# A change to a kernel

A Trainium2 kernel in raw Bass. Each change is traced through the code before it is run; then its result is given, and at the end why.

## The inputs

The reference program's inputs, by name, type and shape:

~~~text
x: float32 [32, 32, 256]
ctx_512: float32 [32, 257, 128]
L0_xattn_Wq: float32 [256, 256]
L0_xattn_bq: float32 [256]
L0_xattn_Wk: float32 [128, 256]
L0_xattn_bk: float32 [256]
L0_xattn_Wv: float32 [128, 256]
L0_xattn_bv: float32 [256]
L0_xattn_Wo: float32 [256, 256]
L0_xattn_bo: float32 [256]
L0_attn_gain: float32 []
L0_attn_w_q: float32 [256, 256]
L0_attn_w_k: float32 [256, 256]
L0_attn_w_v: float32 [256, 256]
L0_attn_w_o: float32 [256, 256]
L0_ffn_gate_w: float32 [8, 256]
L0_ffn_beta: float32 [8]
L0_ffn_gate_proj_w: float32 [8, 256, 512]
L0_ffn_up_proj_w: float32 [8, 256, 512]
L0_ffn_down_proj_w: float32 [8, 512, 256]
L0_ffn_shared_gate_w: float32 [1, 256, 512]
L0_ffn_shared_up_w: float32 [1, 256, 512]
L0_ffn_shared_down_w: float32 [1, 512, 256]
~~~

## The kernel

This version passes the check below. Parts that the changes do not touch are left out, as marked.

~~~python
import concourse.bass as bass
from concourse import mybir
from contextlib import ExitStack
F32 = mybir.dt.float32
F32R = mybir.dt.float32r
F16 = mybir.dt.float16
I32 = mybir.dt.int32
U32 = mybir.dt.uint32
ALU = mybir.AluOpType
ACT = mybir.ActivationFunctionType
AX = mybir.AxisListType
B, S, E = 32, 32, 256
LK, C = 257, 128
H, D = 16, 16
NE, M = 8, 512
P = 128
TOK = B * S
NT = TOK // P
SPT = P // S
G = 4
UW = 65
VP = 66
WW = 264
WD = WW + 16
TILES = (2 * TOK + NE * (P - 1)) // P
LN_EPS = 1e-5
# ... lines 27 to 33 stand in the diff
RW = E + 8
NR = 7
NV = 6
W4T = 3
def perceiver_kernel(nc, a, out, xs_dram, u_dram):
    ctx = ExitStack()
    with ctx:
        def sb(name, shape, dt=F32, stack=ctx):
            return stack.enter_context(nc.sbuf_tensor(name, shape, dt))
        def sem(name):
            return ctx.enter_context(nc.semaphore(name))
        quad = ctx.enter_context(nc.psum_tensor("quad", [P, 4, 512], F32))
        bank = [quad[:, i, :] for i in range(4)] + [ctx.enter_context(nc.psum_tensor(f"bank{i}", [P, 512], F32)) for i in range(4, 8)]
        ident = sb("ident", [P, P])
        ident16 = sb("ident16", [P, P], F16)
        head_mask = sb("head_mask", [P, 8, 16])
        tri = sb("tri", [P, P])
        far_f = [sb(f"far_f{i}", [P, P]) for i in range(2)]
        far = [sb(f"far{i}", [P, P], F16) for i in range(2)]
        ones = sb("ones", [P, P])
# ... lines 54 to 56 left out
        shift_c = sb("shift_c", [P, 1])
        pad_row = sb("pad_row", [P, RW])
        acc = sb("acc", [P, NT, E])
# ... lines 60 to 63 left out
        wk = sb("wk", [P, E])
        wv = sb("wv", [P, E])
        wo = sb("wo", [P, 2, E])
        bqkv = sb("bqkv", [P, 3, 2])
# ... lines 68 to 74 stand in the diff
        xnT = sb("xnT", [P, 2, TOK], F32, st)
        x = sb("x", [P, NT, E], F32, st)
# ... lines 77 to 88 stand in the diff
        prob = [sb(f"prob{i}", [P, G, LK], F32, sa) for i in range(4)]
        cTs = sb("cT", [P, 8 * LK], F32, sa)
        cT = [cTs[:, 4 * LK * i:4 * LK * (i + 1)].rearrange("p (b n) -> p b n", b=4) for i in range(2)]
        oT = cTs[:, 0:2 * TOK].rearrange("p (h n) -> p h n", h=2)
        qm = [sb(f"qm{i}", [P, 2, 4, S, 4], F32, sa) for i in range(2)]
        kT = [sb(f"kT{i}", [P, 2, LK], F32, sa) for i in range(3)]
        v_hi = [sb(f"v_hi{i}", [P, 2, G, VP], F16, sa) for i in range(NV)]
        v_lo = [sb(f"v_lo{i}", [P, 2, G, VP], F16, sa) for i in range(NV)]
        negmax = [sb(f"negmax{i}", [P, G], F32, sa) for i in range(4)]
        p16 = [sb(f"p16{i}", [P, 2, 2, 2, 256], F16, sa) for i in range(2)]
        pT = [sb(f"pT{i}", [P, 2, 8, P], F16, sa) for i in range(3)]
        un = [sb(f"un{i}", [P, WW], F32, sa) for i in range(4)]
        wide = [sb(f"wide{i}", [P, 4 * WD], F32, sa) for i in range(2)]
        den = [sb(f"den{i}", [P, G, 4], F32, sa) for i in range(2)]
        cat = [sb(f"cat{i}", [P, E], F32, sa) for i in range(2)]
        ccT = [sb(f"ccT{i}", [P, 2, P], F32, sa) for i in range(2)]
        clT = sb("clT", [P, B], F32, sa)
        clb = sb("clb", [P, B, S], F32, sa)
        bo_f = sb("bo_f", [P, E], F32, sa)
        wss = sb("wss", [P, 4, 2], F32, sa)
        wsc = sb("wsc", [P, 4, 2], F32, sa)
        sa.close()
        sc = ExitStack()
        wdn = sb("wdn", [P, NE, 4, E], F32, sc)
# ... lines 113 to 121 left out
        lg = sb("lg", [P, NT, NE], F32, sc)
        sel = sb("sel", [P, NT, NE], F32, sc)
# ... lines 124 to 126 left out
        oh = sb("oh", [P, 2, NT, NE], F32, sc)
        both = sb("both", [P, NT, NE], F32, sc)
        tmp = sb("tmp", [P, 2, NT, NE], F32, sc)
        gate = sb("gate", [P, 2, NT], F32, sc)
        before = sb("before", [P, NE, NT + 1], F32, sc)
        cz = sb("cz", [P, NE, NT + 1], F32, sc)
        cm = sb("cm", [P, NE, NT + 1], F32, sc)
        slot = sb("slot", [P, NT, NE], F32, sc)
        cmpk = sb("cmpk", [P, NE, 8], F32, sc)
        ntile = sb("ntile", [P, NE], F32, sc)
        tend = sb("tend", [P, NE + 1], F32, sc)
        cmpj = sb("cmpj", [P, 24, NE], F32, sc)
# ... lines 139 to 143 left out
        wgu = sb("wgu", [P, NE, 2, 2, M], F32, sc)
# ... lines 145 to 156 left out
        def s_(names):
            return [sem(n) for n in names.split()]
        ld_x, ld_w, ld_m, ld_b, ld_s, ld_e, ld_d, xs_pad = s_("ld_x ld_w ld_m ld_b ld_s ld_e ld_d xs_pad")
# ... lines 160 to 166 stand in the diff
        id_ok, mask_ok, id16_ok, cl_ok, v_ones = s_("id_ok mask_ok id16_ok cl_ok v_ones")
        ln1_stat, ln1_dev = s_("ln1_stat ln1_dev")
        w4_sq, w4_rt, w4_n, w4_ps, w4_ok = s_("w4_sq w4_rt w4_n w4_ps w4_ok")
        LNT_ps, lnt_out, Q_ps, qm_ok = s_("LNT_ps lnt_out Q_ps qm_ok")
        K0_ps, K1_ps, k0_out, k1_out, V_ps, v_his, v_los = s_("K0_ps K1_ps k0_out k1_out V_ps v_his v_los")
        S_ps, mx, exps, p_his, p_los, p_last = s_("S_ps mx exps p_his p_los p_last")
        U_ps, u_out = s_("U_ps u_out")
        turned = s_("turned0 turned1 turned2")
        un_out = s_("un_out0 un_out1 un_out2 un_out3")
        wide_in = s_("wide_in0 wide_in1")
# ... lines 177 to 184 stand in the diff
        stored = sem("stored")
        wh_g, wh_u, wl_g, wl_u, xh_ok, yr_out = s_("wh_g wh_u wl_g wl_u xh_ok yr_out")
        N_BIAS = 3
# ... lines 188 to 199 left out
        def pair(p):
            return slice(2 * p * P, (2 * p + 2) * P)
        def qk_bank(t):
            return bank[(0, 1, 2, 0, 5, 6, 6, 7)[t]]
        def vt_bank(p):
# ... lines 205 to 210 stand in the diff
                def context(g):
                    sp.dma_start(cT[g % 2][:, :, :], a["ctxT"][g]).then_inc(ld_c[g % 2], 16)
                sp.dma_start(x[:, 0:1, :], x_rows[:, 0:1, :]).then_inc(ld_x0, 16)
# ... lines 214 to 221 left out
                sp.dma_start(clT[:, :], a["clT"]).then_inc(ld_g, 16)
                sp.dma_start(gwT[:, :, :], a["gwT"]).then_inc(ld_g, 16)
# ... lines 224 to 237 left out
                for n in range(B):
                    t, j = divmod(n, 4)
                    if n + 1 < B:
# ... lines 241 to 251 left out
                sp.dma_start(sgu[:, 0, :, :], a["L0_ffn_shared_gate_w"].rearrange("a (k p) m -> p (a k) m", p=P)).then_inc(ld_s, 16)
                sp.dma_start(sgu[:, 1, :, :], a["L0_ffn_shared_up_w"].rearrange("a (k p) m -> p (a k) m", p=P)).then_inc(ld_s, 16)
                sp.dma_start(sdn[:, :, :], a["L0_ffn_shared_down_w"].rearrange("a (k p) n -> p (a k) n", p=P)).then_inc(ld_s, 16)
                sp.wait_ge(pool_k, 3)
                sp.dma_start(xs_dram.rearrange("(j p) e -> p j e", p=P),
                             pad_row[:, :].rearrange("p (a e) -> p a e", a=1).to_broadcast([P, TILES, RW])).then_inc(xs_pad, 16)
                for e in range(NE):
                    sp.dma_start(wgu[:, e, 0, :, :], a["L0_ffn_gate_proj_w"][e].rearrange("(k p) m -> p k m", p=P)).then_inc(ld_e, 16)
                    sp.dma_start(wgu[:, e, 1, :, :], a["L0_ffn_up_proj_w"][e].rearrange("(k p) m -> p k m", p=P)).then_inc(ld_e, 16)
                sp.wait_ge(W2_ps, NT)
                for e in range(NE):
# ... lines 263 to 265 left out
                for t in range(NT):
                    sp.wait_ge(y_out, t + 1)
                    sp.dma_start(out_rows[:, t, :], acc[:, t, :]).then_inc(stored, 16)
                    if t == NT // 2:
                        sp.wait_ge(scat, 16 * 2 * NT)
# ... lines 271 to 280 left out
            def _(pool):
                links = [0]
                def link(ins):
                    links[0] += 1
                    ins.then_inc(pool_c, 1)
                    pool.wait_ge(pool_c, links[0])
                link(pool.memset(ident[:, :], 0.0))
                pool.affine_select(out=ident[:, :], in_=ident[:, :], compare_op=ALU.not_equal, fill=1.0,
# ... lines 289 to 293 left out
                link(pool.affine_select(out=head_mask[:, :, :], in_=head_mask[:, :, :], compare_op=ALU.is_ge, fill=0.0,
                                        base=15, pattern=[[16, 8], [0, 16]], channel_multiplier=-1))
                pool.tensor_tensor(out=mask4[:, :], in0=head_mask[:, 0:4, 0], in1=head_mask[:, 4:8, 0], op=ALU.add).then_inc(mask_ok, 1)
# ... lines 297 to 305 stand in the diff
                pool.dma_start(bo[:, :], a["L0_xattn_bo"].partition_broadcast(P)).then_inc(ld_b, 16)
                pool.dma_start(beta[:, :], a["L0_ffn_beta"].partition_broadcast(P)).then_inc(ld_b, 16)
                pool.dma_start(gain[:, :], a["L0_attn_gain"].partition_broadcast(P)).then_inc(ld_b, 16)
# ... lines 309 to 312 left out
                def split(n, h):
# ... lines 314 to 317 left out
                    pool.tensor_scalar(out=p16[n % 2][:, h, 0, :, :], in0=prob[n % 4][:, h2, 0:256], scalar1=1.0, scalar2=0.0,
                                       op0=ALU.mult, op1=ALU.add).then_inc(p_his, 1)
                    pool.wait_ge(p_his, 2 * n + h + 1)
                    pool.tensor_tensor(out=p16[n % 2][:, h, 1, :, :], in0=prob[n % 4][:, h2, 0:256], in1=p16[n % 2][:, h, 0, :, :],
                                       op=ALU.subtract).then_inc(p_los, 1)
                def bias(t):
                    pool.wait_ge(ln_rows, t + 1)
                    pool.tensor_tensor(out=x[:, t, :], in0=x[:, t, :], in1=bo_f[:, :], op=ALU.add).then_inc(res_bias, 1)
                def far_factor(i, step):
# ... lines 327 to 329 left out
                    elif step < 5:
                        link(pool.affine_select(out=head, in_=head, compare_op=ALU.not_equal, fill=(1.0, FAR)[i], base=-S * (step - 1),
                                                pattern=[[-1, 8], [0, 16]], channel_multiplier=1))
                    elif step < 9:
                        link(pool.affine_select(out=far_f[i][:, :], in_=far_f[i][:, :], compare_op=ALU.not_equal, fill=(1.0, -FAR)[i],
                                                base=-(S * (step - 5) + 8), pattern=[[0, P]], channel_multiplier=1))
                    else:
                        pool.tensor_copy(far[i][:, :], far_f[i][:, :]).then_inc(far_ok, 1)
                for n in range(B):
# ... lines 339 to 342 left out
                    pool.tensor_copy(un[j][:, 4 * UW:WW], prob[n % 4][:, :, 256:257].rearrange("p g a -> p (g a)")).then_inc(p_last, 1)
                    if n == 3:
                        pool.wait_ge(ld_g, 32)
                        pool.tensor_copy(clb[:, :, :], clT[:, :].rearrange("p (b a) -> p b a", a=1).to_broadcast([P, B, S])).then_inc(cl_ok, 1)
                    if n in (8, 9):
                        pool.wait_ge(w4_rt, 1)
                        for w in (2 * n - 16, 2 * n - 15):
                            for o in range(2):
                                pool.tensor_scalar(out=wraw[:, w, o, :], in0=wraw[:, w, o, :], scalar1=wsc[:, w, o:o + 1], scalar2=1.0,
                                                   op0=ALU.mult, op1=ALU.mult).then_inc(w4_n, 1)
# ... lines 353 to 360 left out
                pool.wait_ge(slot_ok, 1)
                pool.wait_ge(xs_pad, 16)
                pool.wait_ge(info_ok, 1)
                for t in range(NT):
                    for r in range(2):
                        pool.indirect_dma_start(xs_dram, bass.IndirectOffsetOnAxis(ap=sl_i[:, r, t:t + 1], axis=0),
                                                xrows[:, t, :], None).then_inc(scat, 16)
# ... lines 368 to 374 left out
            def _(act):
                def copy(o, i):
                    return act.activation(o, i, ACT.Copy)
# ... lines 378 to 381 left out
                def n2_out_(p):
                    act.wait_ge(N2_ps, p + 1)
                    copy(xnT[:, :, pair(p)], bank[6][:, :].rearrange("p (k n) -> p k n", k=2)).then_inc(n2_out, 1)
                def n3_out_(p):
                    act.wait_ge(N3_ps, p + 1)
                    copy(xnT[:, :, pair(p)], bank[2 + p % 2][:, :].rearrange("p (k n) -> p k n", k=2)).then_inc(n3_out, 1)
                def qk_out_(t):
                    act.wait_ge(QK_ps, t + 1)
                    wait(act, ss_ok, t - 1)
                    act.activation(sq[t % 2][:, :], qk_bank(t)[:, :], ACT.Square).then_inc(sq_ok, 1)
                    copy(qk[:, t, :], qk_bank(t)[:, :]).then_inc(qk_out, 1)
# ... lines 393 to 398 stand in the diff
                    act.activation(rn[:, tiles, :], ss[:, tiles, :], ACT.Sqrt).then_inc(rt_ok, 1)
                def weights_(t):
                    act.wait_ge(SB_ps, t + 1)
                    if t == 0:
                        act.wait_ge(p_los, 2 * B)
                        act.wait_ge(p_last, B)
                    elif t >= 4:
                        act.wait_ge(OB_ps, t - 3)
                    act.activation(prob[t % 4][:, :, 0:256], quad[:, :, 0:256], ACT.Exp, bias=shift_c[:, 0:1]).then_inc(exb, 1)
# ... lines 408 to 414 left out
                def v_hi_(m):
                    act.wait_ge(V_ps, m + 1)
                    wait(act, U_ps, m - NV + 1)
                    copy(v_hi[m % NV][:, :, :, 0:64].rearrange("p t g d -> p (t g) d"), bank[5][:, :].rearrange("p (n d) -> p n d", d=64)).then_inc(v_his, 1)
                def lnt_out_(t):
                    act.wait_ge(LNT_ps, t + 1)
                    copy(xnT[:, :, t * P:(t + 1) * P], bank[4][:, 0:2 * P].rearrange("p (k n) -> p k n", k=2)).then_inc(lnt_out, 1)
                def cc_out_(t):
                    act.wait_ge(CC_ps, t + 1)
                    copy(ccT[t % 2][:, :, :], bank[4][:, 0:2 * P].rearrange("p (k n) -> p k n", k=2)).then_inc(cc_out, 1)
                def exp_(m, h):
# ... lines 426 to 429 left out
                    for g in (2 * h, 2 * h + 1):
                        act.activation(prob[m % 4][:, g, :], quad[:, g, 0:LK], ACT.Exp, bias=negmax[m % 4][:, g:g + 1]).then_inc(exps, 1)
                def u_out_(n):
                    act.wait_ge(U_ps, n + 1)
                    wait(act, un_out[n % 4], 16 * (n // 4))
                    copy(un[n % 4][:, 0:4 * UW], bank[7][:, 0:4 * UW]).then_inc(u_out, 1)
# ... lines 436 to 459 left out
                for n in range(B - 3):
# ... lines 461 to 463 left out
                    if n + 4 < B:
# ... lines 465 to 467 left out
                    if n + 4 < B:
                        k_out(n + 4, 1)
                    exp_(n + 3, 1)
                    if n + 4 < B:
# ... lines 472 to 485 left out
                    if t in (W4T, W4T + 1) and j < 2:
                        i = 2 * (t - W4T) + j
                        act.wait_ge(w4_ps, i + 1)
                        copy(w4T[:, i % 2, 2 * (i // 2):2 * (i // 2) + 2, :], bank[4][:, :].rearrange("p (w o) -> p w o", w=2)).then_inc(w4_ok, 1)
                    if n == B - 5:
# ... lines 491 to 496 left out
                u_out_(B - 3)
                qk_out_(2)
                u_out_(B - 2)
# ... lines 500 to 505 left out
                u_out_(B - 1)
                weights_(0)
                qk_out_(5)
                weights_(1)
# ... lines 510 to 532 stand in the diff
                    wait(act, hid_ok, q - 1)
                    act.activation(sg[s][:, :], bank[2 * s][:, :], ACT.Silu).then_inc(silu_ok, 1)
                def hidden(q):
                    act.wait_ge(HT_ps, q + 1)
                    wait(act, Y_ps, q - 1)
                    copy(hT[q % 2][:, :, :], bank[5][:, :].rearrange("p (k n) -> p k n", k=4)).then_inc(ht_out, 1)
                def high(k):
                    e = act.value_load(te_i[0:1, k:k + 1], min_val=0, max_val=NE - 1)
                    if k > 0:
                        act.wait_ge(GU_ps, NT + k - 1)
                    for n in range(2):
                        copy(wh[k % 2][:, n, :, :], wgu[:, bass.ds(e, 1), n, :, :].rearrange("p a k m -> p (a k) m")).then_inc((wh_g, wh_u)[n], 1)
# ... lines 545 to 552 left out
                for q in range(NT - 1):
                    silu(q + 1)
                    hidden(q)
                    if q == NT - 3:
                        act.wait_ge(te_ok, 1)
                        act.wait_ge(ld_e, 16 * 2 * NE)
                        high(0)
                    if q == 0:
                        act.wait_ge(gl_ok, 1)
                        act.activation(gate[:, :, :], gate[:, :, :], ACT.Exp, scale=-1.0).then_inc(ge_ok, 1)
# ... lines 563 to 572 left out
            def _(dve):
                links = [0]
                def link(ins):
                    links[0] += 1
                    ins.then_inc(dve_c, 1)
                    dve.wait_ge(dve_c, links[0])
                def tt(o, i0, i1, op):
                    return dve.tensor_tensor(out=o, in0=i0, in1=i1, op=op)
# ... lines 581 to 587 left out
                def first_norm(i, span):
                    dve.wait_ge(ln1_dev, i + 1)
                    link(dve.reciprocal(ln_rs[:, span], ln_rs[:, span]))
                def masked_q(t):
                    dve.wait_ge(Q_ps, t + 1)
                    wait(dve, S_ps, 8 * (t - 1))
                    for f in range(2):
                        dve.scalar_tensor_tensor(out=qm[t % 2][:, f, :, :, :].rearrange("p b q h -> p (b q) h"),
# ... lines 596 to 598 left out
                                                 op0=ALU.add, op1=ALU.mult).then_inc(qm_ok, 1)
                def v_lo_(m):
                    dve.wait_ge(v_his, m + 1)
                    tt(v_lo[m % NV][:, :, :, 0:64].rearrange("p t g d -> p (t g) d"), bank[5][:, :].rearrange("p (n d) -> p n d", d=64),
# ... lines 603 to 607 left out
                def sums_(t):
                    dve.wait_ge(wide_in[t % 2], 16 * (t // 2 + 1))
                    total, plast = sums(t)
                    link(tt(den[t % 2][:, :, :], total, plast, ALU.add))
                    dve.reciprocal(den[t % 2][:, :, :], den[t % 2][:, :, :]).then_inc(den_ok, 1)
                def last_key(t):
                    dve.wait_ge(VL_ps, t + 1)
                    tt(cat[t % 2][:, :].rearrange("p (g h d) -> p g h d", g=G, h=4), bank[4][:, 0:E].rearrange("p (g h d) -> p g h d", g=G, h=4),
                       sums(t)[1].rearrange("p g (h a) -> p g h a", a=1).to_broadcast([P, G, 4, D]), ALU.mult).then_inc(vl_out, 1)
                def cat_(t):
# ... lines 618 to 620 left out
                    link(tt(c4, c4, diag(t), ALU.add))
                    tt(c4, c4, den[t % 2][:, :, :].rearrange("p g (h a) -> p g h a", a=1).to_broadcast([P, G, 4, D]), ALU.mult).then_inc(cat_ok, 1)
                def x2_(t):
                    dve.wait_ge(WO_ps, t + 1)
                    dve.wait_ge(res_bias, t + 1)
                    tt(x[:, t, :], x[:, t, :], bank[4][:, 0:E], ALU.add).then_inc(x2_ok, 1)
# ... lines 627 to 629 left out
                def first_rows(t):
                    dve.tensor_scalar(out=xn[:, t, :], in0=x[:, t, :], scalar1=ln_mv[:, t, 0:1], scalar2=ln_rs[:, t:t + 1],
                                      op0=ALU.subtract, op1=ALU.mult).then_inc(ln_rows, 1)
# ... lines 633 to 636 left out
                def invert(i, signal, span):
                    tiles = slice(*span)
                    dve.wait_ge(signal, i + 1)
                    link(dve.reciprocal(ln_rs[:, tiles], ln_rs[:, tiles]))
                def norm_rows(t, signal):
                    dve.tensor_scalar(out=xn[:, t, :], in0=x[:, t, :], scalar1=ln_mv[:, t, 0:1], scalar2=ln_rs[:, t:t + 1],
                                      op0=ALU.subtract, op1=ALU.mult).then_inc(signal, 1)
# ... lines 644 to 646 left out
                def scales(g):
# ... lines 648 to 650 left out
                    link(dve.tensor_scalar(out=r, in0=r, scalar1=D ** -0.5, scalar2=MP_EPS, op0=ALU.mult, op1=ALU.add))
                    link(dve.reciprocal(r, r))
                    link(dve.scalar_tensor_tensor(out=rw[:, tiles, :], in0=r[:, :, 0:H], scalar=S ** -0.5, in1=r[:, :, H:2 * H],
                                                  op0=ALU.mult, op1=ALU.mult))
                def qn_(t):
                    dve.wait_ge(qk_out, t + 1)
                    tt(heads(qk[:, t, 0:E]), heads(qk[:, t, 0:E]), rw[:, t, :].rearrange("p (h a) -> p h a", a=1).to_broadcast([P, H, D]),
# ... lines 658 to 667 stand in the diff
                    dve.scalar_tensor_tensor(out=x[:, t, :], in0=xn[:, t, :], scalar=MP_MIX, in1=x[:, t, :], op0=ALU.mult,
                                             op1=ALU.add).then_inc(x3_ok, 1)
                def x3_stats(t):
                    dve.wait_ge(x3_ok, t + 1)
# ... lines 672 to 679 left out
                dve.tensor_copy(ident16[:, :], ident[:, :]).then_inc(id16_ok, 1)
# ... lines 681 to 698 left out
                for n in range(B - 3):
# ... lines 700 to 711 left out
                    if n + 4 < B:
# ... lines 713 to 715 left out
                    if n == 0:
                        dve.wait_ge(BO_ps, 1)
                        dve.wait_ge(ld_b, 16 * N_BIAS)
                        tt(bo_f[:, :], bank[4][:, 0:E], bo[:, :], ALU.add).then_inc(bo_ok, 1)
                    if n == 5:
                        dve.wait_ge(w4_dev, 1)
                        link(dve.tensor_scalar(out=wsc[:, :, :], in0=wsc[:, :, :], scalar1=E ** -0.5, scalar2=MP_EPS, op0=ALU.mult, op1=ALU.add))
                        link(dve.reciprocal(wsc[:, :, :], wsc[:, :, :]))
                        dve.tensor_scalar(out=wsc[:, :, :], in0=wsc[:, :, :], scalar1=gain[:, 0:1], scalar2=E ** -0.5, op0=ALU.mult,
                                          op1=ALU.mult).then_inc(w4_rt, 1)
# ... lines 726 to 761 left out
                o_(0)
                x2_(NT - 1)
                x2_stats(NT - 1)
                dve.wait_ge(x2_st, NT)
                gather(SPANS[2], n2_stat)
                o_(1)
# ... lines 768 to 775 stand in the diff
                o_(3)
                ss_(6)
                ss_(7)
                scales(2)
                x3_(1)
                qn_(6)
                qn_(7)
                x3_(2)
# ... lines 784 to 793 stand in the diff
                invert(0, n3_dev, SPANS[0])
                norm_rows(0, n3_rows)
                norm_rows(1, n3_rows)
                o_(6)
# ... lines 798 to 802 left out
                o_(7)
# ... lines 804 to 810 left out
                gather(SPANS[2], n3_stat)
                invert(2, n3_dev, SPANS[2])
                norm_rows(6, n3_rows)
# ... lines 814 to 821 stand in the diff
                link(last)
                for t in range(NT):
                    last = dve.max_index(tidx[:, t, :], top[:, t, :], sel[:, t, :])
                link(last)
                link(dve.tensor_copy(tix[:, :, :], tidx[:, :, 0:2].rearrange("p t r -> p r t")))
                for r in range(2):
                    last = tt(oh[:, r, :, :], iota_f[:, 0:NE].rearrange("p (a e) -> p a e", a=1).to_broadcast([P, NT, NE]),
                              tix[:, r, :].rearrange("p (t a) -> p t a", a=1).to_broadcast([P, NT, NE]), ALU.is_equal)
                link(last)
                tt(both[:, :, :], oh[:, 0, :, :], oh[:, 1, :, :], ALU.add).then_inc(both_ok, 1)
                for r in range(2):
                    last = tt(tmp[:, r, :, :], oh[:, r, :, :], lg[:, :, :], ALU.mult)
                link(last)
                dve.tensor_reduce(gate[:, :, :], tmp[:, :, :, :], axis=AX.X, op=ALU.add).then_inc(gl_ok, 1)
                def up(q):
# ... lines 837 to 840 left out
                    tt(hid[s][:, :], sg[s][:, :], bank[2 * s + 1][:, :], ALU.mult).then_inc(hid_ok, 1)
# ... lines 842 to 845 left out
                link(dve.tensor_scalar(out=sel[:, 0, :], in0=iota_f[:, 0:8], scalar1=float(P), scalar2=None, op0=ALU.mult))
                up(0)
                dve.wait_ge(RK_ps, 1)
                link(dve.tensor_copy(cz[:, :, 1:NT + 1], bank[4][:, 64:128].rearrange("p (t e) -> p e t", t=NT)))
                link(dve.tensor_tensor_scan(before[:, :, :].rearrange("p e t -> p (e t)"), cm[:, :, :].rearrange("p e t -> p (e t)"),
                                            cz[:, :, :].rearrange("p e t -> p (e t)"), 0.0, ALU.mult, ALU.add))
                link(tt(cmpk[:, :, :], before[:, :, NT:NT + 1].to_broadcast([P, NE, 8]),
                        sel[:, 0:1, :].to_broadcast([P, NE, 8]), ALU.is_gt))
                link(dve.tensor_reduce(ntile[:, :], cmpk[:, :, :], axis=AX.X, op=ALU.add))
                link(dve.tensor_tensor_scan(tend[:, 1:NE + 1], ones[:, 0:NE], ntile[:, :], 0.0, ALU.mult, ALU.add))
                link(dve.tensor_scalar(out=sel[:, 1, :], in0=tend[:, 0:NE], scalar1=float(P), scalar2=None, op0=ALU.mult))
                link(tt(slot[:, :, :], before[:, :, 0:NT].rearrange("p e t -> p t e"), sel[:, 1:2, :].to_broadcast([P, NT, NE]), ALU.add))
                link(tt(slot[:, :, :], slot[:, :, :], bank[4][:, 128:192].rearrange("p (t e) -> p t e", t=NT), ALU.add))
                for r in range(2):
                    last = tt(tmp[:, r, :, :], oh[:, r, :, :], slot[:, :, :], ALU.mult)
                link(last)
                link(dve.tensor_reduce(sl_f[:, :, :], tmp[:, :, :, :], axis=AX.X, op=ALU.add))
                dve.tensor_copy(sl_i[:, :, :], sl_f[:, :, :]).then_inc(slot_ok, 1)
                up(1)
                dve.wait_ge(ge_ok, 1)
# ... lines 866 to 868 left out
                dve.reciprocal(xrows[:, :, E + 3:E + 5].rearrange("p t r -> p r t"), gate[:, :, :]).then_inc(info_ok, 1)
                link(tt(cmpj[:, :, :], iota_f[:, 0:24].rearrange("p (j a) -> p j a", a=1).to_broadcast([P, 24, NE]),
                        tend[:, 1:NE + 1].rearrange("p (a e) -> p a e", a=1).to_broadcast([P, 24, NE]), ALU.is_ge))
                link(dve.tensor_reduce(te_f[:, :], cmpj[:, :, :], axis=AX.X, op=ALU.add))
                dve.tensor_scalar(out=te_i[:, :], in0=te_f[:, :], scalar1=float(NE - 1), scalar2=None, op0=ALU.min).then_inc(te_ok, 1)
                def xt_(k):
                    dve.wait_ge(XT_ps, k + 1)
                    row = xrow[k % NR]
                    dve.scalar_tensor_tensor(out=ghit[k % 2][:, :], in0=row[:, E + 1:E + 3], scalar=te_f[:, k:k + 1], in1=row[:, E + 3:E + 5],
                                             op0=ALU.is_equal, op1=ALU.mult).then_inc(g_hit, 1)
# ... lines 879 to 885 left out
                def y_(q):
                    s = q % 2
                    dve.wait_ge(Y_ps, q + 1)
                    tt(acc[:, q, :], x[:, q, :], bank[6 + s][:, 0:E], ALU.add).then_inc(y_out, 1)
# ... lines 890 to 896 left out
                for q in range(1, NT - 1):
# ... lines 898 to 901 left out
                    if q == NT - 3:
                        dve.wait_ge(te_ok, 1)
                        dve.wait_ge(scat, 16 * 2 * NT)
# ... lines 905 to 914 left out
            def _(pe):
                def mm(o, l, r, first=True, last=True):
                    return pe.matmul(o, l, r, start=first, stop=last)
                def k_(m, f):
# ... lines 919 to 926 left out
                    mm(bank[6 + f][:, 0:LK], wk[:, f * P:(f + 1) * P], cT[m // 4 % 2][:, m % 4, :]).then_inc((K0_ps, K1_ps)[f], 1)
# ... lines 928 to 932 left out
                def s_(m, h):
                    t, j = divmod(m, 4)
                    pe.wait_ge((k0_out, k1_out)[h], m + 1)
                    if j == 0:
                        pe.wait_ge(qm_ok, 2 * t + h + 1)
                    if m > 0:
                        pe.wait_ge(exps, 4 * (m - 1) + 2 * h + 2)
                    for r in range(2):
                        rows = slice(64 * r, 64 * r + 64)
                        last = mm(quad[:, 2 * h + r, 0:LK], qm[t % 2][rows, h, j, :, :].rearrange("p q h -> p (q h)"), kT[m % 3][rows, h, :])
                    last.then_inc(S_ps, 1)
                def u_(n):
                    pe.wait_ge(turned[n % 3], 32 * (n // 3 + 1))
                    pe.wait_ge(v_los, n + 1)
                    pe.wait_ge(k1_out, min(n + 4, B))
# ... lines 948 to 956 left out
                def lnt_(t):
                    pe.wait_ge(ln_rows, t + 1)
# ... lines 959 to 974 left out
                def vl_(t):
                    pe.wait_ge(cl_ok, 1)
                    mm(bank[4][:, 0:E], clb[:, 4 * t:4 * t + 4, :].rearrange("f b s -> f (b s)"), wv[:, :]).then_inc(VL_ps, 1)
# ... lines 978 to 1029 left out
                def transposed(dst, p):
                    for k in range(2):
                        for i in range(2):
                            last = pe.transpose(dst[:, (2 * k + i) * P:(2 * k + i + 1) * P], xn[:, 2 * p + i, k * P:(k + 1) * P], ident[:, :])
                    return last
                def n2_(p):
                    pe.wait_ge(n2_rows, 2 * p + 2)
                    if p == 0:
                        pe.wait_ge(k0_out, B)
# ... lines 1039 to 1041 left out
                def qk_(t):
                    pe.wait_ge(n2_out, t // 2 + 1)
                    if t < 3:
                        pe.wait_ge(exps, 4 * B)
                    elif t == 3:
                        pe.wait_ge(qk_out, 1)
                    elif t == 4:
                        pe.wait_ge(v_los, B)
                    elif t == 7:
                        pe.wait_ge(x3_ok, 1)
                    for k in range(2):
                        last = mm(qk_bank(t)[:, :], xnT[:, k, t * P:(t + 1) * P], w4T[:, k, 0:2, :].rearrange("p w o -> p (w o)"), k == 0, k == 1)
                    last.then_inc(QK_ps, 1)
                def vt_(p):
                    if p == 2:
                        pe.wait_ge(u_out, B)
                    elif p == 3:
                        pe.wait_ge(qk_out, 7)
                    else:
                        pe.wait_ge((exps, vt_out)[p], (4 * B, 1)[p])
                    for h in range(2):
                        for k in range(2):
                            last = mm(vt_bank(p)[:, h * 256:(h + 1) * 256], w4T[:, k, 2, h * P:(h + 1) * P], xnT[:, k, pair(p)], k == 0, k == 1)
                    last.then_inc(VT_ps, 1)
                def sb_(t):
                    pe.wait_ge(qn_ok, t + 1)
                    if t == 0:
                        pe.wait_ge(far_ok, 2)
                        pe.wait_ge(qk_out, 4)
                        pe.wait_ge(vt_out, 2)
                    else:
                        pe.wait_ge(exb, t)
                    for h in range(2):
                        for b in range(4):
                            rows = slice(S * b, S * b + S)
                            mm(quad[:, b, h * P:(h + 1) * P], far[0][rows, :], far[1][rows, :], True, False)
                        for b in range(4):
                            rows = slice(S * b, S * b + S)
                            last = mm(quad[:, b, h * P:(h + 1) * P], qk[rows, t, E + h * P:E + (h + 1) * P], qk[rows, t, h * P:(h + 1) * P], False, True)
                    last.then_inc(SB_ps, 1)
# ... lines 1082 to 1088 stand in the diff
                    else:
                        pe.wait_ge(o_out, t - 1)
# ... lines 1091 to 1099 stand in the diff
                        pe.wait_ge(vt_out, 3)
                    elif t == 1:
                        pe.wait_ge(qk_out, NT)
                    elif t == 2:
                        pe.wait_ge(vt_out, NT // 2)
                    else:
                        pe.wait_ge(x3_ok, t - 1)
                    for k in range(2):
                        last = mm(w2_bank(t)[:, 0:E], oT[:, k, t * P:(t + 1) * P], w4T[:, k, 3, :], k == 0, k == 1)
                    last.then_inc(W2_ps, 1)
                def n3_(p):
                    pe.wait_ge(n3_rows, 2 * p + 2)
                    if p == 0:
                        pe.wait_ge(exb, NT)
# ... lines 1114 to 1128 stand in the diff
                def up_half(q, n):
                    s = q % 2
                    if n == 0:
                        wait(pe, silu_ok, q - 1)
                    else:
                        wait(pe, hid_ok, q - 1)
                    o = bank[2 * s + n][:, :]
                    if q < NT:
                        for k in range(2):
                            last = mm(o, xnT[:, k, q * P:(q + 1) * P], sgu[:, n, k, :], k == 0, k == 1)
                    else:
                        if n == 0:
                            pe.wait_ge(xt_out, q - NT + 1)
                        pe.wait_ge((wl_g, wl_u)[n], q - NT + 1)
                        for k in range(2):
                            mm(o, xh[s][:, k, :], wh[s][:, n, k, :], k == 0, False)
                            mm(o, xh[s][:, k, :], wl[s][:, n, k, :], False, False)
                            last = mm(o, xl[s][:, k, :], wh[s][:, n, k, :], False, k == 1)
                    last.then_inc(G_ps if n == 0 else GU_ps, 1)
                def hidden(q):
                    pe.wait_ge(hid_ok, q + 1)
                    wait(pe, ht_out, q)
                    for k in range(4):
                        last = pe.transpose(bank[5][:, k * P:(k + 1) * P], hid[q % 2][:, k * P:(k + 1) * P], ident[:, :])
                    last.then_inc(HT_ps, 1)
                def down(q):
# ... lines 1155 to 1158 left out
                    for k in range(4):
# ... lines 1160 to 1163 left out
                        last = mm(bank[6 + s][:, 0:E], hT[s][:, k, :], r, k == 0, k == 3)
                    last.then_inc(Y_ps, 1)
                def rows(k):
                    pe.wait_ge(row_in[k % NR], (k // NR + 1) * 16)
                    wait(pe, xt_out, k)
                    for f in range(2):
                        last = pe.transpose(bank[4][:, f * P:(f + 1) * P], xrow[k % NR][:, f * P:(f + 1) * P], ident[:, :])
# ... lines 1171 to 1183 left out
                s_(0, 0)
                s_(0, 1)
# ... lines 1186 to 1188 left out
                s_(1, 0)
                s_(1, 1)
# ... lines 1191 to 1196 left out
                s_(2, 0)
                s_(2, 1)
                pe.wait_ge(v_ones, 2 * NV)
                for n in range(B - 3):
                    s_(n + 3, 0)
                    u_(n)
                    if n + 4 < B:
                        k_(n + 4, 0)
                    s_(n + 3, 1)
                    inner(n)
                    if n + 4 < B:
# ... lines 1208 to 1210 left out
                    if n == B - 5:
# ... lines 1212 to 1215 left out
                inner(B - 3)
                qk_(1)
                vt_(0)
                u_(B - 3)
                inner(B - 2)
                qk_(2)
                u_(B - 2)
# ... lines 1223 to 1228 left out
                u_(B - 1)
                sb_(0)
                qk_(5)
                sb_(1)
                vt_(2)
                pe.wait_ge(x2_ok, NT - 1)
                vl_(NT - 1)
# ... lines 1236 to 1252 stand in the diff
                sb_(5)
# ... lines 1254 to 1281 stand in the diff
                for q in range(NT - 1):
                    up_half(q + 1, 0)
                    hidden(q)
                    if q == NT - 2:
                        rows(0)
                    up_half(q + 1, 1)
                    down(q)
                pe.wait_ge(te_ok, 1)
                for k in range(-1, TILES):
                    q = NT + k
                    if k + 1 < TILES:
                        up_half(q + 1, 0)
# ... lines 1294 to 1297 left out
                    if k + 1 < TILES:
                        up_half(q + 1, 1)
                    if k == 0:
                        pe.wait_ge(ld_d, 16 * NE)
                    down(q)
_INS = ['x', 'L0_xattn_Wq', 'L0_xattn_Wk', 'L0_xattn_Wv', 'L0_xattn_Wo', 'L0_xattn_bo', 'L0_attn_gain', 'L0_attn_w_q', 'L0_attn_w_k', 'L0_attn_w_v', 'L0_attn_w_o',
        'L0_ffn_beta', 'L0_ffn_gate_proj_w', 'L0_ffn_up_proj_w', 'L0_ffn_down_proj_w',
        'L0_ffn_shared_gate_w', 'L0_ffn_shared_up_w', 'L0_ffn_shared_down_w']
def kernel(**inputs):
    import numpy as _np
# ... lines 1308 to 1310 left out
    nc = _bacc.Bacc("TRN2", target_bir_lowering=False, num_devices=1)
    arrays, aps = {}, {}
    given = {name: _np.asarray(inputs[name]) for name in _INS}
# ... lines 1314 to 1320 stand in the diff
        if v.ndim == 0:
            v = v.reshape(1)
        arrays[f"in_{name}"] = v
# ... lines 1324 to 1329 left out
    return r.results[0]["out_0"][0:TOK].reshape(B, S, E)
~~~

## The check

Each version is built for the chip and then run in the instruction-level simulator with its race detector on. The run must end, and the outputs must be finite and agree with the reference within bounds. A version can fail by a data race, a semaphore race, a deadlock, NaN or inf, wrong values, a read of memory that it has not written, or a refusal by the build. The simulator fills memory that was never written with NaN and refuses most reads of bytes that still belong to an earlier tile.

## Change 1, to the kernel above

~~~diff
--- before.py
+++ after.py
@@ -27,7 +27,6 @@
 MP_EPS = 1e-4
 MP_MIX = 0.5 / (0.5 ** 2 + 0.5 ** 2) ** 0.5
 ATT_SHIFT = -20.0
-VW = S + 1
 EARLY = 6
 SPANS = ((0, 4), (4, 6), (6, 8))
 FAR = 16384.0
@@ -68,7 +67,7 @@
         mask4 = sb("mask4", [P, 4])
         bo = sb("bo", [P, E])
         gain = sb("gain", [P, 1])
-        gwT = sb("gwT", [P, 2, NE])
+        gwT = sb("gwT", [P, 2, S])
         beta = sb("beta", [P, NE])
         st = ExitStack()
         w4T = sb("w4T", [P, 2, 4, E], F32, st)
@@ -77,12 +76,12 @@
         xrows = sb("xrows", [P, NT, RW], F32, st)
         xn = xrows[:, :, 0:E]
         sa = ExitStack()
-        vT = sb("vT", [P, 2, B, VW], F32, sa)
+        vT = sb("vT", [P, 2, B, S], F32, sa)
         sq = [sb(f"sq{i}", [P, 512], F32, sa) for i in range(2)]
         ss = sb("ss", [P, NT, 32], F32, sa)
         rn = sb("rn", [P, NT, 32], F32, sa)
         rw = sb("rw", [P, NT, H], F32, sa)
-        rden = [sb(f"rden{i}", [P, 8], F32, sa) for i in range(2)]
+        rden = [sb(f"rden{i}", [P, E], F32, sa) for i in range(2)]
         qk = sb("qk", [P, NT, 512], F32, sa)
         wraw = qk[:, 0:4, :].rearrange("p w (o n) -> p w o n", o=2)
         wsq = qk[:, 4:8, :].rearrange("p w (o n) -> p w o n", o=2)
@@ -160,7 +159,7 @@
         ld_x0, ld_q, ld_k, ld_v, ld_g = s_("ld_x0 ld_q ld_k ld_v ld_g")
         ld_c = s_("ld_c0 ld_c1")
         pool_k, pool_c, dve_c, act_c = s_("pool_k pool_c dve_c act_c")
-        ln_rows, vt_ones = s_("ln_rows vt_ones")
+        ln_rows, ones_ok = s_("ln_rows ones_ok")
         n2_stat, n2_dev, n2_rows, N2_ps, n2_out = s_("n2_stat n2_dev n2_rows N2_ps n2_out")
         n3_stat, n3_dev, n3_rows, N3_ps, n3_out = s_("n3_stat n3_dev n3_rows N3_ps n3_out")
         res_bias = sem("res_bias")
@@ -177,8 +176,8 @@
         VL_ps, vl_out, cat_ok, CC_ps, cc_out, WO_ps, x2_ok, x2_st, BO_ps, bo_ok = s_("VL_ps vl_out cat_ok CC_ps cc_out WO_ps x2_ok x2_st BO_ps bo_ok")
         eps_ok, w4_dev, den_ok = s_("eps_ok w4_dev den_ok")
         QK_ps, qk_out, sq_ok, ss_ok, rt_ok, VT_ps, vt_out = s_("QK_ps qk_out sq_ok ss_ok rt_ok VT_ps vt_out")
-        qn_ok, SB_ps, exb, far_ok, OB_ps, o_out, W2_ps, x3_ok = s_("qn_ok SB_ps exb far_ok OB_ps o_out W2_ps x3_ok")
-        LG_ps, both_ok, RK_ps, gl_ok, ge_ok, te_ok, slot_ok, scat = s_("LG_ps both_ok RK_ps gl_ok ge_ok te_ok slot_ok scat")
+        qn_ok, SB_ps, exb, far_ok, OB_ps, on_ok, OT_ps, o_out, W2_ps, x3_ok = s_("qn_ok SB_ps exb far_ok OB_ps on_ok OT_ps o_out W2_ps x3_ok")
+        LG_ps, lg_out, LGT_ps, both_ok, RK_ps, gl_ok, ge_ok, te_ok, slot_ok, scat = s_("LG_ps lg_out LGT_ps both_ok RK_ps gl_ok ge_ok te_ok slot_ok scat")
         row_in = s_("row_in0 row_in1 row_in2 row_in3 row_in4 row_in5 row_in6")
         g_hit, g_sel, added, info_ok = s_("g_hit g_sel added info_ok")
         XT_ps, xt_out, G_ps, GU_ps, silu_ok, hid_ok, HT_ps, ht_out, Y_ps, y_out = s_("XT_ps xt_out G_ps GU_ps silu_ok hid_ok HT_ps ht_out Y_ps y_out")
@@ -205,6 +204,8 @@
             return bank[(3, 3, 7, 6)[p]]
         def w2_bank(t):
             return bank[7 if t == 0 else 6 + t % 2]
+        def ob_bank(t):
+            return bank[5 - t % 2]
         with nc.Block() as block:
             @block.sync
             def _(sp):
@@ -297,9 +298,9 @@
                 for i in range(NV):
                     for v, one in ((v_hi, 1.0), (v_lo, 0.0)):
                         pool.memset(v[i][:, :, :, UW - 1:UW], one).then_inc(v_ones, 1)
-                for ap, v in ((ones, 1.0), (tri, 1.0), (shift_c, ATT_SHIFT)):
+                for ap, v in ((tri, 1.0), (shift_c, ATT_SHIFT)):
                     link(pool.memset(ap[:, :], v))
-                pool.memset(vT[:, :, :, S:VW], 1.0).then_inc(vt_ones, 1)
+                pool.memset(ones[:, :], 1.0).then_inc(ones_ok, 1)
                 link(pool.affine_select(out=tri[:, :], in_=tri[:, :], compare_op=ALU.is_ge, fill=0.0,
                                         base=-1, pattern=[[1, P]], channel_multiplier=-1))
                 pool.iota(iota_i[:, :], pattern=[[1, 32]], base=0, channel_multiplier=0).then_inc(pool_k, 1)
@@ -393,6 +394,9 @@
                 def vt_out_(p):
                     act.wait_ge(VT_ps, p + 1)
                     copy(vT[:, :, 8 * p:8 * p + 8, 0:S], vt_bank(p)[:, :].rearrange("p (h b s) -> p h b s", h=2, b=8)).then_inc(vt_out, 1)
+                def ot_out_(t):
+                    act.wait_ge(OT_ps, t + 1)
+                    copy(oT[:, :, t * P:(t + 1) * P], ob_bank(t)[:, 0:E].rearrange("p (k n) -> p k n", k=2)).then_inc(o_out, 1)
                 def root(g):
                     tiles = slice(*SPANS[g])
                     act.wait_ge(ss_ok, SPANS[g][1])
@@ -510,23 +514,35 @@
                 vt_out_(2)
                 cc_out_(NT - 1)
                 weights_(2)
+                ot_out_(0)
                 deviation(n2_stat, n2_dev, 2, SPANS[2])
                 weights_(3)
+                ot_out_(1)
                 root(1)
                 n2_out_(3)
+                ot_out_(2)
                 qk_out_(6)
                 qk_out_(7)
                 root(2)
                 vt_out_(3)
-                for t in range(4, NT):
-                    weights_(t)
+                ot_out_(3)
+                weights_(4)
+                weights_(5)
+                weights_(6)
+                ot_out_(4)
+                weights_(7)
+                ot_out_(5)
                 deviation(n3_stat, n3_dev, 0, SPANS[0])
+                ot_out_(6)
                 n3_out_(0)
                 n3_out_(1)
+                ot_out_(7)
                 deviation(n3_stat, n3_dev, 1, SPANS[1])
                 n3_out_(2)
                 deviation(n3_stat, n3_dev, 2, SPANS[2])
                 n3_out_(3)
+                act.wait_ge(LG_ps, 1)
+                copy(acc[:, 0, :], bank[4][:, 0:E]).then_inc(lg_out, 1)
                 def silu(q):
                     s = q % 2
                     act.wait_ge(G_ps, q + 1)
@@ -658,10 +674,8 @@
                        ALU.mult).then_inc(qn_ok, 1)
                 def o_(t):
                     dve.wait_ge(OB_ps, t + 1)
-                    blk = bank[5 - t % 2][:, 0:8 * VW].rearrange("p (n v) -> p n v", n=8)
-                    link(dve.reciprocal(rden[t % 2][:, :], blk[:, :, S]))
-                    tt(oT[:, :, t * P:(t + 1) * P].rearrange("p h (b s) -> p h b s", b=4), blk[:, :, 0:S].rearrange("p (h b) s -> p h b s", h=2),
-                       rden[t % 2][:, :].rearrange("p (h b a) -> p h b a", h=2, a=1).to_broadcast([P, 2, 4, S]), ALU.mult).then_inc(o_out, 1)
+                    link(dve.reciprocal(rden[t % 2][:, :], ob_bank(t)[:, E:2 * E]))
+                    tt(acc[:, t, :], ob_bank(t)[:, 0:E], rden[t % 2][:, :], ALU.mult).then_inc(on_ok, 1)
                 def x3_(t):
                     dve.wait_ge(W2_ps, t + 1)
                     link(tt(xn[:, t, :], xn[:, t, :], w2_bank(t)[:, 0:E], ALU.add))
@@ -768,8 +782,8 @@
                 invert(2, n2_dev, SPANS[2])
                 norm_rows(6, n2_rows)
                 norm_rows(7, n2_rows)
+                o_(2)
                 x3_(0)
-                o_(2)
                 scales(1)
                 qn_(4)
                 qn_(5)
@@ -784,10 +798,10 @@
                 x3_stats(0)
                 x3_stats(1)
                 x3_stats(2)
+                o_(4)
                 x3_(3)
                 x3_stats(3)
                 gather(SPANS[0], n3_stat)
-                o_(4)
                 o_(5)
                 x3_(4)
                 x3_stats(4)
@@ -814,8 +828,9 @@
                 norm_rows(7, n3_rows)
                 dve.wait_ge(pool_k, 1)
                 link(dve.tensor_copy(iota_f[:, :], iota_i[:, :]))
-                dve.wait_ge(LG_ps, 1)
-                link(dve.tensor_copy(lg[:, :, :], bank[4][:, 0:NT * NE].rearrange("p (t e) -> p t e", t=NT)))
+                dve.wait_ge(LGT_ps, 1)
+                link(dve.tensor_copy(lg[:, :, :].rearrange("p (g c) e -> p g c e", c=2),
+                                     bank[4][:, E:2 * E].rearrange("p (c g n) -> p g c n", c=2, g=4)[:, :, :, 0:NE]))
                 link(tt(sel[:, :, :], lg[:, :, :], beta[:, :].rearrange("p (a e) -> p a e", a=1).to_broadcast([P, NT, NE]), ALU.add))
                 for t in range(NT):
                     last = dve.max(top[:, t, :], sel[:, t, :])
@@ -1082,7 +1097,7 @@
                 def ob_(t):
                     pe.wait_ge(vt_out, t // 2 + 1)
                     if t == 0:
-                        pe.wait_ge(vt_ones, 1)
+                        pe.wait_ge(ones_ok, 1)
                         pe.wait_ge(qk_out, 5)
                     elif t == 1:
                         pe.wait_ge(x2_ok, NT)
@@ -1091,9 +1106,15 @@
                     pe.wait_ge(exb, t + 1)
                     for h in range(2):
                         for b in range(4):
-                            n = 4 * h + b
-                            last = mm(bank[5 - t % 2][:, n * VW:(n + 1) * VW], prob[t % 4][:, b, h * P:(h + 1) * P], vT[:, h, 4 * t + b, :])
+                            mm(ob_bank(t)[S * b:S * b + S, h * P:(h + 1) * P], vT[:, h, 4 * t + b, :], prob[t % 4][:, b, h * P:(h + 1) * P])
+                    for b in range(4):
+                        last = mm(ob_bank(t)[S * b:S * b + S, E:2 * E], ones[:, 0:S], prob[t % 4][:, b, 0:E])
                     last.then_inc(OB_ps, 1)
+                def ot_(t):
+                    pe.wait_ge(on_ok, t + 1)
+                    for k in range(2):
+                        last = pe.transpose(ob_bank(t)[:, k * P:(k + 1) * P], acc[:, t, k * P:(k + 1) * P], ident[:, :])
+                    last.then_inc(OT_ps, 1)
                 def w2_(t):
                     pe.wait_ge(o_out, t + 1)
                     if t == 0:
@@ -1114,15 +1135,19 @@
                     elif p > 1:
                         pe.wait_ge(n3_out, p - 1)
                     transposed(bank[2 + p % 2], p).then_inc(N3_ps, 1)
-                def lg_(t):
-                    pe.wait_ge(n3_out, t // 2 + 1)
-                    if t == 0:
-                        pe.wait_ge(ld_g, 32)
-                        pe.wait_ge(o_out, NT)
+                def lg_():
+                    pe.wait_ge(n3_out, NT // 2)
+                    pe.wait_ge(ld_g, 32)
+                    pe.wait_ge(o_out, NT)
                     for k in range(2):
-                        last = mm(bank[4][:, t * NE:(t + 1) * NE], xnT[:, k, t * P:(t + 1) * P], gwT[:, k, :], k == 0, k == 1)
-                    if t == NT - 1:
-                        last.then_inc(LG_ps, 1)
+                        for g in range(4):
+                            last = mm(bank[4][S * g:S * g + S, 0:E], gwT[:, k, :], xnT[:, k, pair(g)], k == 0, k == 1)
+                    last.then_inc(LG_ps, 1)
+                def lgt_():
+                    pe.wait_ge(lg_out, 1)
+                    for c in range(2):
+                        last = pe.transpose(bank[4][:, E + c * P:E + (c + 1) * P], acc[:, 0, c * P:(c + 1) * P], ident[:, :])
+                    last.then_inc(LGT_ps, 1)
                 te = {}
                 def expert(k):
                     te[k] = pe.value_load(te_i[0:1, k:k + 1], min_val=0, max_val=NE - 1)
@@ -1236,17 +1261,21 @@
                 ob_(0)
                 sb_(2)
                 cc_(NT - 1)
+                ot_(0)
                 wo_(NT - 1)
                 ob_(1)
                 sb_(3)
+                ot_(1)
                 w2_(0)
                 ob_(2)
                 n2_(3)
+                ot_(2)
                 ob_(3)
                 qk_(6)
                 qk_(7)
                 vt_(3)
                 w2_(1)
+                ot_(3)
                 w2_(2)
                 sb_(4)
                 w2_(3)
@@ -1254,28 +1283,28 @@
                 ob_(4)
                 sb_(6)
                 ob_(5)
+                ot_(4)
+                sb_(7)
                 w2_(4)
-                sb_(7)
+                ot_(5)
                 ob_(6)
                 w2_(5)
                 n3_(0)
+                ot_(6)
                 ob_(7)
                 n3_(1)
                 w2_(6)
-                lg_(0)
-                lg_(1)
+                ot_(7)
+                pe.wait_ge(ld_s, 16 * 3)
+                pe.wait_ge(n3_out, 1)
+                up_half(0, 0)
                 w2_(7)
-                lg_(2)
-                lg_(3)
                 n3_(2)
-                lg_(4)
-                lg_(5)
+                up_half(0, 1)
                 n3_(3)
-                pe.wait_ge(ld_s, 16 * 3)
-                up_half(0, 0)
-                lg_(6)
-                lg_(7)
-                up_half(0, 1)
+                lg_()
+                up_half(1, 0)
+                lgt_()
                 pe.wait_ge(both_ok, 1)
                 mm(bank[4][:, 64:128], ones[:, :], both[:, :, :].rearrange("p t e -> p (t e)"))
                 mm(bank[4][:, 128:192], tri[:, :], both[:, :, :].rearrange("p t e -> p (t e)")).then_inc(RK_ps, 1)
@@ -1314,7 +1343,7 @@
     c = _np.asarray(inputs["ctx_512"])
     given["ctxT"] = c.reshape(NT, 4, LK, C).transpose(0, 3, 1, 2)
     given["clT"] = c[:, LK - 1, :].T
-    given["gwT"] = _np.asarray(inputs["L0_ffn_gate_w"]).T.reshape(2, P, NE).transpose(1, 0, 2)
+    given["gwT"] = _np.pad(_np.asarray(inputs["L0_ffn_gate_w"]).T.reshape(2, P, NE).transpose(1, 0, 2), ((0, 0), (0, 0), (0, S - NE)))
     given["bqkv"] = _np.stack([_np.asarray(inputs["L0_xattn_" + n]).reshape(2, P) for n in ("bq", "bk", "bv")]).transpose(2, 0, 1)
     for name, v in given.items():
         v = _np.ascontiguousarray(v)
~~~

### Trace

1. Diff in order.
 - `VW` removed; `gwT` grows from `[P,2,8]` to `[P,2,32]`; `vT` loses its ones column; `rden` grows to `[P,E]`.
 - Semaphores: `vt_ones` becomes `ones_ok`; `on_ok`, `OT_ps`, `lg_out`, `LGT_ps` are new. `ob_bank(t)` is bank 5 for even t, bank 4 for odd t.
 - Pool: `ones` is filled after the `tri` and `shift_c` links and signals `ones_ok`.
 - ACT: `ot_out_` calls are added, and a copy of `bank[4]` to `acc[:, 0, :]`.
 - DVE: `o_` divides into `acc[:, t, :]`; two calls move; `lg` is read from a transposed layout.
 - PE: `ob_` writes tokens on partitions; `ot_`, `lg_()` and `lgt_()` are new; the tail is reordered, with `up_half(0,0)`, `up_half(0,1)` and a new `up_half(1,0)`.
 - Host: `gwT` is padded by 24 columns.

2. `ob_` shapes. S=32, P=128. For b=0..3 the value matmul has stationary `vT[:, h, 4t+b, :]` `[128,32]` and moving `[128,128]`, with output partitions 32b..32b+31 and columns h*128..h*128+127. The starts 0, 32, 64 and 96 are legal column tiles. The sums are `[32,256]` in columns 256..511, so the bank is exactly full at 512 fp32. Each matmul is a closed group, so clearing has-written bits (the Trainium skill, "PSUM — Partial Sum Buffer") leaves every result intact.

3. Does division match the sum? Row 32b+s, column h*128+c holds the value sum for one query feature. `ones[:,0:S]` against `prob[:, b, 0:E]` gives the same column's denominator in the same row. They match. `acc[:, t, :]` is tokens by features, `ot_` transposes both 128-column halves, and `ot_out_` writes `oT[:, k, t*P:(t+1)*P]`, the old layout.

4. Does the in-place transpose overwrite unread bytes? `o_` reads columns 0:E and then increments `on_ok`; `ot_` waits for `on_ok` t+1. ACT waits for `OT_ps` t+1, and `o_out` now follows ACT's read. `w2_` still waits for `o_out`. For t=2, t=4 and t=7, the printed `o_out >= t-1` in `ob_` covers the evacuation of tile t-2 in the same bank. That closes bank reuse.

5. Are `ones` and `acc` valid? The `ones` memset increments `ones_ok`, and `ob_(0)` waits for it before the first matmul read. `acc` row t is written by `o_(t)` before `ot_(t)` reads it. The final `y_` writes come much later. `acc[:,0,:]` is reused by ACT only after `LG_ps`, and `lg_` waits for `o_out` NT, so `ot_(0)` has long completed.

6. Do the moved operations form a cycle? `ot_(0)` needs `o_(0)`, printed directly before `x2_(NT-1)` on DVE. `ot_(1)` needs `o_(1)`. `o_(2)` now precedes `x3_(0)`, while PE issues `ob_(2)` after `w2_(0)`; `w2_(0)` needs `o_out` 1 from ACT after `weights_(2)`. No printed edge closes a loop. `o_(4)` before `x3_(3)` needs `ob_(4)`, which follows `w2_(3)` on PE; `w2_(3)` needs `x3_ok` 2, already delivered by `x3_(1)`. That also closes.

7. `lg_()` accumulation: k=0 for g=0..3 clears quadrants 0..3 separately, then k=1 adds. Each output is `[32,256]`, four quadrants filling 128 rows, and the padded `gwT` columns are zero. ACT's copy reads all written bytes. `lgt_` waits for `lg_out`.

8. Where does each logit land? `pair(g)` is columns 256g..256g+255, so half c of that range is tile 2g+c. After `lgt_`, tile 2g+c sits at column 256 + 128c + 32g + n. The source view is `"p (c g n) -> p c g n"`, shape `[128,2,4,8]`. The destination view is `"p (g c) e -> p g c e"`, shape `[128,4,2,8]`. In element order, source item 1 is c=0, g=1, i.e. tile 2, and destination item 1 is tile 1. Item 4 of the source is c=1, g=0, tile 1; its destination is tile 4. Thus six of the eight tiles get another tile's logits. Either the builder rejects unequal shapes, or routing and gates are wrong. The printed lines do not decide which.

9. Does the early `up_half` fit the loop after it? The first hoisted call, q=0, writes bank 0 after `n3_(0)`'s `exb` NT wait, and `up_half(0,1)` writes bank 1. `up_half(1,0)` writes bank 2 after `lg_`'s `n3_out` 4, so `n3_(2)`'s evacuation is complete. The first issue is ordered.
 The last hunk ends at the `RK_ps` matmul, directly before the printed loop `for q in range(NT - 1): up_half(q + 1, 0)`. This loop is unchanged, so q=0 issues `up_half(1,0)` again. Does anything stop the second write? In `up_half(1,0)` the guard is `wait(pe, silu_ok, 0)`, which demands nothing.

10. Count `G_ps`. `up_half(0,0)` gives 1, the added `up_half(1,0)` gives 2, the loop's `up_half(1,0)` gives 3, and `up_half(2,0)` gives 4. ACT's `silu(1)` waits for `G_ps` 2, met by the added call, and reads `bank[2]`. PE then writes all of `bank[2]` again. Between them PE waits for `both_ok`, set by DVE from the logits; nothing in that chain depends on `silu(1)`. The read and the second write have no order.

11. A later trip: `silu(2)` waits for `G_ps` 3 and reads `bank[0]`. The third increment is the duplicate for q=1; `up_half(2,0)`, which writes `bank[0]`, increments only to 4. So `silu(2)` can read while PE writes, or read tile 0's old products. Its other wait, `hid_ok` 1, concerns DVE's consumption of tile 0. Every later `silu(q)` is one increment early. The Trainium skill ("PSUM — Partial Sum Buffer") says a TensorE write and a ScalarE read in one bank and quadrant at once raise a collision, and that the hardware does not arbitrate.

12. Is this a semaphore race instead? All `G_ps` increments come from PE, whose matmuls complete in program order by the skill page "TensorE: Matmul & The Clock Gate". The wait is met by a determined increment, just the wrong one. The fault is in the memory access.

13. Ranking. The duplicated `up_half(1, 0)` leaves `bank[2]` and then `bank[0]` accesses unordered on every schedule, which the race detector meets during the run. The permuted `lg` copy would give wrong values at the end, or a refusal at build if shapes are compared. The forecast is a data race first, with those two as the alternatives.

Verdict before the run: it fails with a data race (chance of passing: 3 in 100).

### Result

The version failed with a data race.

~~~text
PsumBankConflict: PSUM bank conflict (core 0): PE WRITE(quad) and the earlier Activation READ(quad) both use PSUM bank 2, partitions 0-31, and nothing orders them: the earlier instruction is Activation instruction #343 and engine PE is only synchronized with Activation instructions through #341.
Prior Instruction I-1944 : ACT Activation wait:S[G_ps]>=2 out=[dt.float32@sg1_set:[[512, 128], [1, 512]]] in=[dt.float32@quad_set+1024:[[2048, 128], [1, 512]], 0, 1, 0] func=ActivationFunctionType.Silu  update:S[silu_ok]++1
Current Instruction I-6359 :  PE Matmult out=[dt.float32@quad_set+1024:[[2048, 128], [1, 512]]] in=[dt.float32@sgu_set:[[2048, 128], [1, 512]], dt.float32@xnT_set+128:[[2048, 128], [1, 128]]] start_tensor_calc=True stop_tensor_calc=False tile_size=(128, 128) tile_position=(0, 0) 
~~~

## Trying a fix

Steps 9 and 10 found this: Activation #343 is `silu(1)`, passed at `G_ps` 2, reading bank 2 (`quad_set+1024`). I-6359 is the loop's repeated `up_half(1, 0)`, while PE is synchronized only through #341. The loop must skip the half already hoisted, which also restores `G_ps`.

~~~diff
--- before.py
+++ after.py
@@ -1310,5 +1310,6 @@
                 mm(bank[4][:, 128:192], tri[:, :], both[:, :, :].rearrange("p t e -> p (t e)")).then_inc(RK_ps, 1)
                 for q in range(NT - 1):
-                    up_half(q + 1, 0)
+                    if q > 0:
+                        up_half(q + 1, 0)
                     hidden(q)
                     if q == NT - 2:
~~~

Each tile's gate half is now issued once, so `G_ps` is q + 1 after tile q and `silu(q)` meets its own products; the early call stays. `hidden(0)` needs only `up(0)`, fed by both hoisted halves. The logit copy reads `"p (c g n) -> p g c n"` into `"p (g c) e -> p g c e"`, so tile order agrees. What remains is a second fault hidden in the left-out lines or the routing values, a modest risk. Chance of passing: 88 in 100.

The patched version passed the check.

The run confirms that the patched version builds, ends and agrees with the reference; it was not run on a chip. `if q > 0:` cures the fault: it drops the repeated call and keeps the hoisted one. The cause's "The loop must skip the half already hoisted" is too strong: dropping the added `up_half(1, 0)` would also leave one issue, but would take back that part of the change.

## Why change 1 failed

A wait on `G_ps` covers the matmuls counted up to its value, not a later write to the same bank. A TensorE write and a ScalarE read that meet in one bank and quadrant raise `PSUM_COLLISION`, and the read mostly gets wrong data. A chip is exposed there if the two overlap, and again where `silu(2)` can read bank 0 before tile 2 is written (not run). Before the change, only the loop issued `up_half(1, 0)`.

The trace in hindsight. The forecast was right. Steps 9 and 10 decided it: the added call and the guard of 0 lead to the pair in the message, `silu(1)`'s read and the repeated call's write. Step 8 is false in "six of the eight tiles get another tile's logits": the printed source view is `"p (c g n) -> p g c n"`, the patched version keeps that copy and its outputs agree with the reference, so the number is zero. Step 13 carries the same error as "the permuted `lg` copy". Step 9's "The last hunk ends at the `RK_ps` matmul" is wrong about the diff, whose last hunk is the host's; that hunk is the last one in the PE stream, and what step 9 says of the loop after it holds. The result also settles step 8's doubt about a build refusal, since both versions were built. Step 11's early `silu` waits are a second effect of the duplicate call and are absent from the patched version. Step 6 closed its orders on printed calls, with some lines between them left out; the passing run ended without deadlock.

To carry over. When a call is hoisted out of a loop, check that the loop no longer issues it, and recount both its semaphore increments and the wait that guards the buffer it would rewrite.
